# A change to a kernel

A Trainium2 kernel in raw Bass. Each change is traced through the code before it is run; then its result is given, and at the end why.

## The inputs

From the reference program:

~~~python
kernel_name = 'mk_early_fusion_d1_tok_img256_r4_c5a8d3'
~~~

The reference program's inputs, by name, type and shape:

~~~text
x: float32 [4, 64, 128, 64]
txt: float32 [4, 128, 64]
L0_tok_W: float32 [64, 1152]
L0_attn_W_in: float32 [128, 64]
L0_attn_conv_w: float32 [64, 1, 4]
L0_attn_conv_b: float32 [64]
L0_attn_W_bc: float32 [128, 64]
L0_attn_b_bc: float32 [128]
L0_attn_W_lam: float32 [64, 64]
L0_attn_b_lam: float32 [64]
L0_attn_A: float32 [64, 64]
L0_attn_W_out: float32 [64, 64]
L0_ffn_Wq_pk: float32 [64, 512]
L0_ffn_pk_keys: float32 [2, 64, 8, 32]
L0_ffn_Wq: float32 [64, 512]
L0_ffn_keys_table: float32 [32768, 64]
L0_ffn_values_table: float32 [32768, 64]
L0_ffn_Wo: float32 [512, 64]
~~~

## The kernel

This version passes the check below. Parts that the changes do not touch are left out, as marked.

~~~python
from contextlib import ExitStack
import numpy as np
import concourse.bass as bass
from concourse import mybir
F32 = mybir.dt.float32
BF16 = mybir.dt.bfloat16
U32 = mybir.dt.uint32
ALU = mybir.AluOpType
ACT = mybir.ActivationFunctionType
AX = mybir.AxisListType
P = 128
BATCH, CHANNELS, TIME, VARS = 4, 64, 128, 64
PATCH, STRIDE = 16, 8
PATCHES = TIME // STRIDE
FREQS = PATCH // 2 + 1
DIM = 64
TEXT = 128
TOKENS = VARS * PATCHES
LEN = TOKENS + TEXT
TILES = LEN // P
STATE = 64
TAPS = 4
PAIRS = STATE // 2
CHUNKS = 3
CH = LEN // CHUNKS
UNITS = CHUNKS * PAIRS
LAG = 4
HEAD_TICKS = PAIRS + LAG
SCAN_TICKS = UNITS + 2 * LAG
HEADS = 8
KEYS = 64
TOP = 16
FOLDED = TOP // 2
KEYDIM = 32
ROW = 2 * DIM
LIMITS = [TOP // (a + 1) for a in range(TOP)]
PLACES = [sum(LIMITS[:a]) for a in range(TOP)]
CANDS = sum(LIMITS)
LOWEST = float(np.finfo(np.float32).min)
MASKED = -1e30
LN_EPS = 1e-5
DECAY_EPS = 1e-6
NORMS = [("in", 0), ("out", 0), ("in", 1), ("in", 2), ("out", 1), ("out", 2)]
PARTS = 3
PICKS = 4
CREDIT = 2
RANK_STEPS = 25
TICKS = ((5, 5, 5, 4), (6, 6, 5, 0), (4, 4, 4, 4), (4, 4, 4, 4), (0, 0, 0, 0),
         (0, 4, 4, 4), (4, 4, 4, 3), (3, 3, 3, 0), (0, 0, 0, 0))
FOLLOWING = {
    (0, 1): [("front", 2, 0)], (0, 2): [("front", 2, 1)], (0, 3): [("front", 2, 2)], (1, 0): [("front", 2, 3)],
    (1, 2): [("out", 1, 0)], (1, 3): [("out", 1, 1), ("out", 1, 2)],
    (3, 3): [("out", 2, 0)], (4, 0): [("out", 2, 1), ("out", 2, 2)],
    (4, 1): [("tok", 0, 0)], (4, 2): [("tok", 1, 0)], (4, 3): [("front", 0, 0), ("front", 0, 1)],
    (5, 0): [("front", 0, 2), ("front", 0, 3)],
    (7, 2): [("out", 0, 0)], (7, 3): [("out", 0, 1), ("out", 0, 2)],
    (8, 0): [("front", 1, 0)], (8, 1): [("front", 1, 1)], (8, 2): [("front", 1, 2)], (8, 3): [("front", 1, 3)],
}
OWN = (("front", 2), ("out", 1), ("out", 2))
def attended(t, s):
    if s:
        return t, s - 1
    return (t - 1, HEADS // 2 - 1) if t else None
def stages(kind):
    if kind == "first":
        for half in range(2):
            yield "tok", half, 0
        for part in range(4):
            yield "front", 0, part
        yield "keys", 0, 0
        yield "ticks", 0, range(HEAD_TICKS)
        for part in range(3):
            yield "out", 0, part
        yield "sim", 0, 0
        for s in range(4):
            yield "rank", 0, s
        yield "sim", 1, 0
        for part in range(4):
            yield "front", 1, part
        yield "step", 0, (0, range(HEAD_TICKS, HEAD_TICKS + TICKS[0][0]))
        yield "query", 0, 0
        return
    ahead = kind == "turn"
    tick = HEAD_TICKS + TICKS[0][0]
    for t in range(TILES):
        for s in range(t == 0, HEADS // 2):
            n = TICKS[t][s] if ahead or tick < SCAN_TICKS else 0
            yield "step", t, (s, range(tick, tick + n))
            tick += n
            if s == 0:
                yield "finish", t - 1, 0
                yield "query", t, 0
            for stage in FOLLOWING.get((t, s), ()):
                if ahead or stage[:2] in OWN:
                    yield stage
        if ahead or t + 2 < TILES:
            yield "sim", t + 2, 0
    if ahead:
        yield "step", TILES, (0, range(tick, tick + TICKS[0][0]))
    else:
        yield "step", TILES - 1, (HEADS // 2, range(0))
    yield "finish", TILES - 1, 0
    if ahead:
        yield "query", TILES, 0
    yield "close", TILES - 1, 0
# ... lines 106 to 135 left out
    def __init__(self, sem, lists):
        self.sem = sem
        self.at = {kind: {key: i for i, key in enumerate(steps)} for kind, steps in lists.items()}
        self.first, self.turn = len(lists["first"]), len(lists["turn"])
    def before(self, kind, b, key):
        i = self.at[kind][key]
        return i if kind == "first" else b * self.turn + (self.first + i)
    def after(self, kind, b, key):
        i = self.at[kind][key] + 1 if key else 0
        return i if kind == "first" else b * self.turn + (self.first + i)
def program(nc, x, text, text_t, w_tok, dft, w_in, conv_w, conv_b, w_bc, b_bc, w_lam, b_lam, decay, w_out,
            w_qpk, keys, w_q, tables, w_o, ident_d, fold_d, causal_d, out):
    kinds = ("first", "turn", "last")
    with ExitStack() as ctx:
        def sb(name, shape, dt=F32):
            return ctx.enter_context(nc.sbuf_tensor(name, shape, dt))
        def ps(name, shape):
            return ctx.enter_context(nc.psum_tensor(name, shape, F32))
        def sem(name):
            return ctx.enter_context(nc.semaphore(name))
        wide = ps("wide", [P, 3, 512])
        small = ps("small", [P, 512])
        attn = ps("attn", [P, 512])
        bwide = ps("bwide", [P, 512])
        cwide = ps("cwide", [P, 512])
        ysum = ps("ysum", [P, 512])
        wide_flat = wide[:].rearrange("p a b -> p (a b)")
        ident = sb("ident", [P, P])
        fold = sb("fold", [P, DIM])
        causal = sb("causal", [P, P])
        dft_s = sb("dft_s", [2 * FREQS, PATCH])
        mean_w = sb("mean_w", [DIM, DIM])
        one_eps = sb("one_eps", [P, 1])
        ln_eps = sb("ln_eps", [P, 1])
        w_eff = sb("w_eff", [P, STRIDE, DIM])
        win = sb("win", [DIM, 3, DIM])
        cw = sb("cw", [P, TAPS])
        cb = sb("cb", [P, 1])
        wbc = sb("wbc", [DIM, P])
        bbc = sb("bbc", [P, 1])
        wlam = sb("wlam", [DIM, 2, DIM])
        blam = sb("blam", [P, 1])
        nblam = sb("nblam", [P, 1])
        wout = sb("wout", [P, DIM])[DIM:P, :]
        coef = sb("coef", [P, PAIRS])
        coef2 = sb("coef2", [P, PAIRS])
        wcomb = sb("wcomb", [DIM, 2 * HEADS * KEYS])
        wq = sb("wq", [DIM, HEADS * DIM])
        wo = sb("wo", [P, HEADS * DIM // P, DIM])
        head_base = sb("head_base", [P, HEADS], U32)
        place = sb("place", [P, CANDS], U32)
        h_both = sb("h_both", [P, LEN])
        h_t, h1_t = h_both[0:DIM, :], h_both[DIM:P, :]
        upad = sb("upad", [P, LEN + TAPS - 1])
        x_c = upad[0:DIM, TAPS - 1:]
        bc_f = sb("bc_f", [P, CH])
        bc_t = sb("bc_t", [P, PARTS, LEN], BF16)
        u_t = sb("u_t", [P, LEN])
        sig = sb("sig", [P, LEN])
        xn_gate = sb("xn_gate", [P, LEN])
        xn_t, gate = xn_gate[0:DIM, :], xn_gate[DIM:P, :]
        carry = sb("carry", [P, PAIRS])
        gy = sb("gy", [P, CH])[DIM:P, :]
        arena = sb("arena", [P, 12 * CH])
        x2 = arena[:, 0:64 * VARS].rearrange("p (t v) -> p t v", v=VARS)
        def ring(first, n):
            return [arena[:, (first + i) * CH:(first + i + 1) * CH] for i in range(n)]
        lam_r, v_r, z_r, hs_r, cy_r = ring(0, 3), ring(3, 3), ring(6, 2), ring(8, 2), ring(10, 2)
        xc, sq, rr = (sb(name, [DIM, CH])[:] for name in ("xc", "sq", "rr"))
        pick = [sb(f"pick{i}", [P, 2, DIM], BF16) for i in range(PICKS)]
        sims = sb("sims", [P, 2 * HEADS, KEYS])
        top_v = sb("top_v", [P, 2 * HEADS, TOP])
        top_i = sb("top_i", [P, 2 * HEADS, TOP], U32)
        idx1 = sb("idx1", [P, HEADS, TOP])
        cand = sb("cand", [P, HEADS, CANDS])
        cand_i = sb("cand_i", [P, HEADS, CANDS])
        best = sb("best", [P, HEADS, TOP])
        best_at = sb("best_at", [P, HEADS, TOP], U32)
        hot = sb("hot", [P, 2, TOP, CANDS])
# ... lines 215 to 220 left out
        rows = sb("rows", [P, HEADS, TOP, ROW])
# ... lines 222 to 239 left out
        def x_place(kind, half):
            return x2_late if kind == "first" and half else x2
# ... lines 242 to 250 left out
        wide_filled = Count(sem("wide_filled"), {k: wide_steps(k) for k in kinds})
        wide_drained = Count(sem("wide_drained"), {k: wide_steps(k) for k in kinds})
        small_filled = Count(sem("small_filled"), {k: small_steps(k, True) for k in kinds})
        small_drained = Count(sem("small_drained"), {k: small_steps(k, False) for k in kinds})
        squared = sem("squared")
        log_ready = sem("log_ready")
        inv_ready = sem("inv_ready")
        newton = sem("newton")
        normed = sem("normed")
        convolved = sem("convolved")
        u_copied = sem("u_copied")
        sig_exp = sem("sig_exp")
        bc_rounded = sem("bc_rounded")
        bc_rest = sem("bc_rest")
        sig_step = sem("sig_step")
        lam_ready = sem("lam_ready")
        lam2_ready = sem("lam2_ready")
        z_log = sem("z_log")
        picked = sem("picked")
        z_ready = sem("z_ready")
        b_ready = sem("b_ready")
        c_ready = sem("c_ready")
        bu_ready = sem("bu_ready")
        scaled = sem("scaled")
        scanned = sem("scanned")
        carried = sem("carried")
        cy_ready = sem("cy_ready")
        y_summed = sem("y_summed")
        gated = sem("gated")
        h1_copied = sem("h1_copied")
        rank_step = sem("rank_step")
# ... lines 282 to 306 left out
        ]
        def ring_free(eng, s, value):
            if not isinstance(value, int) or value > 0:
                eng.wait_ge(s, value)
        def plain(eng):
            eng.sem_inc(passed, 1)
        def norm_of(i, where, c):
            return len(NORMS) * i + NORMS.index((where, c))
        def cols_of(c):
            return slice(c * CH, (c + 1) * CH)
        def tick_batch(b, v):
            return (b, v) if v < SCAN_TICKS else (b + 1, v - SCAN_TICKS)
        def unit_at(v, behind):
            head = v < HEAD_TICKS
            u = v - behind - (0 if head else LAG)
            return u if (0 if head else PAIRS) <= u < (PAIRS if head else UNITS) else None
        block = ctx.enter_context(nc.Block())
        @block.sync
        def _(sync):
            for dst, src in ((dft_s[:], dft), (w18, w_tok)):
                sync.dma_start(dst, src).then_inc(fourier_in, 16)
            for dst, src in loads:
                sync.dma_start(dst, src).then_inc(weights_in, 16)
            def load_half(kind, b, i, half):
                lo = 64 * half
                place = x_place(kind, half)
                if half and kind != "first":
                    sync.wait_ge(wide_filled.sem, wide_filled.after(kind, b, ("tok", 0)))
                elif not half:
                    ring_free(sync, y_summed, UNITS * i)
                sync.dma_start(place[0:CHANNELS, :, :], x[i, :, lo:lo + 64, :]).then_inc(x_in[half], 16)
                if half == 0:
                    sync.dma_start(place[CHANNELS:P, :, :],
                                   x[i, :, STRIDE:STRIDE + 64, :]).then_inc(x_in[0], 16)
                    ring_free(sync, h1_copied, CHUNKS * i)
                    sync.dma_start(h_t[:, TOKENS:LEN], text_t[i]).then_inc(text_in, 16)
                else:
                    last = 64 - STRIDE
                    sync.dma_start(place[CHANNELS:P, 0:last, :],
                                   x[i, :, lo + STRIDE:TIME, :]).then_inc(x_in[1], 16)
                    sync.dma_start(place[CHANNELS:P, last:64, :],
                                   x[i, :, TIME - 1:TIME, :].broadcast_to([CHANNELS, STRIDE, VARS])
                                   ).then_inc(x_in[1], 16)
            def store(b, t):
                sync.wait_ge(out_ready, TILES * b + t + 1 + CREDIT)
                sync.dma_start(out[b, t * P:(t + 1) * P, :], out_s[:]).then_inc(stored, 16)
            sync.sem_inc(stored, 16 * CREDIT)
            for half in range(2):
                load_half("first", 0, 0, half)
            for b in range(BATCH - 1):
                for t in range(TILES):
                    if t in (3, 4):
                        load_half("turn", b, b + 1, t - 3)
                    store(b, t)
            for t in range(TILES):
                store(BATCH - 1, t)
            sync.wait_ge(stored, 16 * (TILES * BATCH + CREDIT))
        @block.gpsimd
        def _(pool):
            nc.gpsimd.iota(head_base[:], [[KEYS * KEYS, HEADS]], base=0,
                           channel_multiplier=0).then_inc(pos_ready, 1)
            nc.gpsimd.iota(place[:], [[1, CANDS]], base=0, channel_multiplier=0).then_inc(pos_ready, 1)
            pool.wait_ge(wide_filled.sem, wide_filled.after("first", 0, "wcomb"))
            pool.wait_ge(set_up, SETUP_STEPS)
            def gather(b):
                for t in range(TILES):
                    g = TILES * b + t
                    for h in range(HEADS):
                        pool.wait_ge(row_i_ready, HEADS // 2 * g + h // 2 + 1)
                        pool.wait_ge(rows_summed[h], g + CREDIT)
                        plain(pool)
                        for j in range(TOP):
                            at = h * TOP + j
                            nc.gpsimd.indirect_dma_start(
                                rows[:, h, j, :], None, tables,
                                bass.IndirectOffsetOnAxis(ap=row_i[:, t % 3, at:at + 1], axis=0),
                            ).then_inc(gathered[h], 16)
            for b in range(BATCH - 1):
                gather(b)
            gather(BATCH - 1)
        @block.scalar
        def _(act):
            nc.scalar.preload_act_table_set(EXP_AND_LN)
            act.wait_ge(weights_in, 16 * len(loads))
            act.wait_ge(set_up, 2)
            nc.scalar.activation(sp[1], sp[0], ACT.Exp).then_inc(spread, 1)
            act.wait_ge(wide_filled.sem, wide_filled.after("first", 0, "weff"))
            nc.scalar.copy(w_eff[:].rearrange("p k o -> p (k o)"), wide_flat[:, 0:512]).then_inc(wide_drained.sem, 1)
            act.wait_ge(set_up, SETUP_STEPS)
            def keys_copy():
                act.wait_ge(wide_filled.sem, wide_filled.after("first", 0, "wcomb"))
                nc.scalar.copy(wcomb[:], wide_flat[0:DIM, 0:1024]).then_inc(wide_drained.sem, 1)
            def full(kind, b, key):
                act.wait_ge(wide_filled.sem, wide_filled.after(kind, b, key))
            def inverse_root(kind, b, i, where, c):
                n = norm_of(i, where, c)
                full(kind, b, (where, c, "var"))
                nc.scalar.activation(sq, wide[0:DIM, 0, 0:CH], ACT.Ln, bias=ln_eps[0:DIM, :]).then_inc(log_ready, 1)
                act.wait_ge(log_ready, n + 1)
                nc.scalar.activation(sq, sq, ACT.Exp, scale=-0.5).then_inc(inv_ready, 1)
            def tok(kind, b, i, half):
                full(kind, b, ("tok", half))
                if half == 0:
                    ring_free(act, h1_copied, CHUNKS * i)
                dst = h_t[:, 0:TOKENS].rearrange("o (v n) -> o n v", n=PATCHES)[:, 8 * half:8 * half + 8, :]
                src = wide[0:DIM, 0, :].rearrange("o (n v) -> o n v", v=VARS)
                nc.scalar.copy(dst, src).then_inc(wide_drained.sem, 1)
            def front(kind, b, i, c, part):
                if part == 1:
                    inverse_root(kind, b, i, "in", c)
                elif part == 2:
                    full(kind, b, ("in", c, "proj"))
                    nc.scalar.copy(upad[:, TAPS - 1:][:, cols_of(c)], wide[:, 1, 0:CH]).then_inc(u_copied, 1)
                    nc.scalar.activation(gate[:, cols_of(c)], wide[DIM:P, 0, 0:CH], ACT.Gelu
                                         ).then_inc(wide_drained.sem, 1)
                    nc.scalar.preload_act_table_set(EXP_AND_LN)
                elif part == 3:
                    full(kind, b, ("in", c, "gates"))
                    nc.scalar.activation(sig[:, cols_of(c)], wide[:, 1, 0:CH], ACT.Exp, bias=nblam[:], scale=-1.0
                                         ).then_inc(sig_exp, 1)
                    nc.scalar.activation(bc_f[:], wide[:, 0, 0:CH], ACT.Identity, bias=bbc[:]
                                         ).then_inc(wide_drained.sem, 1)
                    act.wait_ge(wide_drained.sem, wide_drained.after(kind, b, ("in", c, "gates")))
                    nc.scalar.copy(bc_t[:, 0, cols_of(c)], bc_f[:]).then_inc(bc_rounded, 1)
                    act.wait_ge(bc_rest, 2 * (CHUNKS * i + c) + 1)
                    nc.scalar.copy(bc_t[:, 1, cols_of(c)], bc_f[:]).then_inc(bc_rounded, 1)
            def tick(i, v):
                u = unit_at(v, 0)
                if u is None:
                    return
                c, p = divmod(u, PAIRS)
                done = UNITS * i + u
                s = sig[:, c * CH:(c + 1) * CH]
                if p == 0:
                    act.wait_ge(sig_step, 2 * (CHUNKS * i + c) + 2)
                ring_free(act, c_ready, done - PICKS + 1)
                nc.scalar.copy(pick[u % PICKS][:], fold[:, 2 * p:2 * p + 2].unsqueeze(2).broadcast_to([P, 2, DIM])
                               ).then_inc(picked, 1)
                ring_free(act, scanned, done - 2)
                nc.scalar.activation(lam_r[u % 3], s, ACT.Exp, scale=coef[:, p:p + 1]).then_inc(lam_ready, 1)
                ring_free(act, scaled, done - 1)
                nc.scalar.activation(z_r[u % 2], s, ACT.Exp, scale=coef2[:, p:p + 1]).then_inc(lam2_ready, 1)
                act.wait_ge(lam2_ready, done + 1)
                nc.scalar.activation(z_r[u % 2], z_r[u % 2], ACT.Ln, bias=one_eps[:], scale=-1.0
                                     ).then_inc(z_log, 1)
                act.wait_ge(z_log, done + 1)
                nc.scalar.activation(z_r[u % 2], z_r[u % 2], ACT.Exp, scale=0.5).then_inc(z_ready, 1)
            def out_of_scan(kind, b, i, c, part):
                if part == 2:
                    inverse_root(kind, b, i, "out", c)
                    act.wait_ge(normed, norm_of(i, "out", c) + 1)
                    nc.scalar.copy(h1_t[:, cols_of(c)], h_t[:, cols_of(c)]).then_inc(h1_copied, 1)
            def query(kind, b, t):
                act.wait_ge(small_filled.sem, small_filled.after(kind, b, ("q", t)))
                nc.scalar.mul(q_t[:].rearrange("p a t -> p (a t)"), small[:], DIM ** -0.5
                              ).then_inc(small_drained.sem, 1)
                act.wait_ge(small_filled.sem, small_filled.after(kind, b, ("res", t)))
                act.wait_ge(out_ready, TILES * b + t - 1 + CREDIT)
                nc.scalar.copy(res[:, t % 3, :], small[:, 0:DIM]).then_inc(small_drained.sem, 1)
            def sim(kind, b, t, g):
                full(kind, b, ("sim", t))
                ring_free(act, rank_step, RANK_STEPS * g)
                nc.scalar.copy(sims[:].rearrange("p g k -> p (g k)"), wide_flat[:, 0:1024]
                               ).then_inc(wide_drained.sem, 1)
            def exponentials(g):
                act.wait_ge(shifted, g + 1)
                ring_free(act, weight_ready, g)
                nc.scalar.activation(expo[:], best[:], ACT.Exp).then_inc(expo_ready, 1)
            def exponential_row(g, t, h):
                act.wait_ge(max_ready, HEADS * g + h + 1)
                nc.scalar.activation(prob[:, 0:(t + 1) * P], wide_flat[:, 0:(t + 1) * P], ACT.Exp,
                                     bias=nmax[:, h:h + 1], accum_out=rsum[:, h:h + 1]
                                     ).then_inc(wide_drained.sem, 1)
            def turned_copy(kind, b, t, h):
                full(kind, b, ("turned", t, h))
                n = (t + 1) * P
                nc.scalar.copy(prob_t[:, 0:n], wide_flat[:, 0:n]).then_inc(wide_drained.sem, 1)
            def weigh(g, t, h):
                act.wait_ge(weight_ready, g + 1)
                act.wait_ge(gathered[h], 16 * TOP * (g + 1))
                for j in range(TOP):
                    last = nc.scalar.mul(rows[:, h, j, :], rows[:, h, j, :], weight[:, t % 3, h, j:j + 1])
                last.then_inc(weighted_odd, 1)
            def row_copy(g, t, h):
                act.wait_ge(rows_summed[h], g + 1 + CREDIT)
                nc.scalar.copy(vals[:, t % TILES, h, :], small[:, DIM:ROW])
                nc.scalar.copy(k_nat[:, h % 2, :], small[:, 0:DIM]).then_inc(small_drained.sem, 1)
# ... lines 494 to 498 left out
                def scan(k):
                    if k < len(ticks):
                        tick(*tick_batch(b, ticks[k]))
# ... lines 502 to 523 left out
            def finish(g):
                act.wait_ge(o_turned, g + 1)
                nc.scalar.copy(o_t[:].rearrange("p c t -> p (c t)"), attn[:]).then_inc(o_t_ready, 1)
            def turn(kind, b):
                for name, a, n in stages(kind):
                    i = b if kind == "first" or (name, a) in OWN else b + 1
                    if name == "keys":
                        keys_copy()
                    elif name == "tok":
                        tok(kind, b, i, a)
                    elif name == "front":
                        front(kind, b, i, a, n)
                    elif name == "ticks":
                        for v in n:
                            tick(0, v)
                    elif name == "out":
                        out_of_scan(kind, b, i, a, n)
                    elif name == "query":
                        query(kind, b, a)
                    elif name == "sim":
                        sim(kind, b, a, TILES * b + a)
                    elif name == "rank" and n == 3:
                        exponentials(0)
                    elif name == "step":
                        step(kind, b, a, *n)
                    elif name == "finish":
                        finish(TILES * b + a)
            turn("first", 0)
            for b in range(BATCH - 1):
                turn("turn", b)
            turn("last", BATCH - 1)
        @block.vector
        def _(dve):
            nc.vector.memset(mean_w[:], 1.0 / DIM)
            nc.vector.memset(upad[:, 0:TAPS - 1], 0.0)
            nc.vector.memset(one_eps[:], 1.0 + DECAY_EPS)
            nc.vector.memset(ln_eps[:], LN_EPS)
            dve.wait_ge(weights_in, 16 * len(loads))
            count = [0]
            def step(ins):
                count[0] += 1
                ins.then_inc(set_up, 1)
                dve.wait_ge(set_up, count[0])
# ... lines 567 to 584 left out
            def full(kind, b, key):
                dve.wait_ge(wide_filled.sem, wide_filled.after(kind, b, key))
            def centre(kind, b, i, where, c):
                full(kind, b, (where, c, "mean"))
                ring_free(dve, normed, norm_of(i, where, c))
                nc.vector.tensor_tensor(xc, h_t[:, cols_of(c)], wide[0:DIM, 0, 0:CH], ALU.subtract
                                        ).then_inc(wide_drained.sem, 1)
                dve.wait_ge(wide_drained.sem, wide_drained.after(kind, b, (where, c, "mean")))
                nc.vector.tensor_tensor(sq, xc, xc, ALU.mult).then_inc(squared, 1)
            def scale(kind, b, i, where, c, dst):
                n = norm_of(i, where, c)
                full(kind, b, (where, c, "var"))
                dve.wait_ge(inv_ready, n + 1)
                nc.vector.tensor_tensor(rr, sq, sq, ALU.mult).then_inc(newton, 1)
                dve.wait_ge(newton, 3 * n + 1)
                nc.vector.scalar_tensor_tensor(rr, wide[0:DIM, 0, 0:CH], LN_EPS, rr, ALU.add, ALU.mult
                                               ).then_inc(wide_drained.sem, 1)
                dve.wait_ge(wide_drained.sem, wide_drained.after(kind, b, (where, c, "var")))
                nc.vector.tensor_scalar(rr, rr, -0.5, 1.5, ALU.mult, ALU.add).then_inc(newton, 1)
                dve.wait_ge(newton, 3 * n + 2)
                nc.vector.tensor_tensor(rr, rr, sq, ALU.mult).then_inc(newton, 1)
                dve.wait_ge(newton, 3 * n + 3)
                nc.vector.tensor_tensor(dst, xc, rr, ALU.mult).then_inc(normed, 1)
            def front(kind, b, i, c, part):
                done = CHUNKS * i + c
# ... lines 610 to 614 left out
                elif part == 2:
                    dve.wait_ge(u_copied, done + 1)
                    lo = c * CH
                    nc.vector.tensor_scalar(u_t[:, cols], upad[:, lo:lo + CH], cw[:, 0:1], cb[:, 0:1],
                                            ALU.mult, ALU.add).then_inc(convolved, 1)
                    for k in range(1, TAPS):
                        dve.wait_ge(convolved, TAPS * done + k)
                        nc.vector.scalar_tensor_tensor(u_t[:, cols], upad[:, lo + k:lo + k + CH], cw[:, k:k + 1],
                                                       u_t[:, cols], ALU.mult, ALU.add).then_inc(convolved, 1)
                else:
                    dve.wait_ge(sig_exp, done + 1)
                    nc.vector.tensor_scalar(sig[:, cols], sig[:, cols], 1.0, None, ALU.add).then_inc(sig_step, 1)
                    dve.wait_ge(sig_step, 2 * done + 1)
                    nc.vector.reciprocal(sig[:, cols], sig[:, cols]).then_inc(sig_step, 1)
                    dve.wait_ge(bc_rounded, 2 * done + 1)
                    nc.vector.tensor_tensor(bc_f[:], bc_f[:], bc_t[:, 0, cols], ALU.subtract).then_inc(bc_rest, 1)
                    dve.wait_ge(bc_rounded, 2 * done + 2)
                    nc.vector.tensor_tensor(bc_t[:, 2, cols], bc_f[:], bc_t[:, 1, cols], ALU.subtract
                                            ).then_inc(bc_rest, 1)
                    dve.wait_ge(convolved, TAPS * done + TAPS)
                    plain(dve)
            def tick(i, v):
                u = unit_at(v, 1)
                if u is not None:
                    c = u // PAIRS
                    done = UNITS * i + u
                    dve.wait_ge(b_ready, done + 1)
                    ring_free(dve, scanned, done - 2)
                    nc.vector.tensor_tensor(v_r[u % 3], bwide[:, 0:CH], u_t[:, c * CH:(c + 1) * CH],
                                            ALU.mult).then_inc(bu_ready, 1)
                u = unit_at(v, 4)
                if u is not None:
                    p = u % PAIRS
                    done = UNITS * i + u
                    dve.wait_ge(scanned, done + 1)
                    nc.vector.tensor_copy(carry[:, p:p + 1], hs_r[u % 2][:, CH - 1:CH]).then_inc(carried, 1)
                    dve.wait_ge(c_ready, done + 1)
                    ring_free(dve, y_summed, done - 1)
                    nc.vector.tensor_tensor(cy_r[u % 2], hs_r[u % 2], cwide[:, 0:CH], ALU.mult
                                            ).then_inc(cy_ready, 1)
                u = unit_at(v, 2)
                if u is not None:
                    done = UNITS * i + u
                    dve.wait_ge(bu_ready, done + 1)
                    dve.wait_ge(z_ready, done + 1)
                    nc.vector.tensor_tensor(v_r[u % 3], z_r[u % 2], v_r[u % 3], ALU.mult).then_inc(scaled, 1)
                u = unit_at(v, 3)
                if u is not None:
                    c, p = divmod(u, PAIRS)
                    done = UNITS * i + u
                    dve.wait_ge(scaled, done + 1)
                    dve.wait_ge(lam_ready, done + 1)
                    start = 0.0
                    if c:
                        start = carry[:, p:p + 1]
                        dve.wait_ge(carried, UNITS * i + u - PAIRS + 1)
                    ring_free(dve, cy_ready, done - 1)
                    nc.vector.tensor_tensor_scan(hs_r[u % 2], lam_r[u % 3], v_r[u % 3], start,
                                                 ALU.mult, ALU.add).then_inc(scanned, 1)
            def out_of_scan(kind, b, i, c, part):
                cols = cols_of(c)
                if part == 0:
                    dve.wait_ge(y_summed, UNITS * i + (c + 1) * PAIRS)
                    nc.vector.tensor_tensor(gy, gate[:, cols], ysum[DIM:P, 0:CH], ALU.mult).then_inc(gated, 1)
                    dve.wait_ge(small_filled.sem, small_filled.after(kind, b, ("out", c)))
                    nc.vector.tensor_tensor(h_t[:, cols], h_t[:, cols], small[0:DIM, 0:CH], ALU.add
# ... lines 681 to 688 left out
                def after(ins):
                    count[0] += 1
                    ins.then_inc(rank_step, 1)
                    dve.wait_ge(rank_step, first + count[0])
                    plain(dve)
# ... lines 694 to 761 left out
            def rows_0(kind, b, t, g, after):
                row_numbers(t, (0,), after)
            def rows_1(kind, b, t, g, after):
                row_numbers(t, (1, 2), after)
            def rows_2(kind, b, t, g, after):
                row_numbers(t, (3,), after)
# ... lines 768 to 774 left out
            RANK_PIECES = (first_eight, next_eight, best_pairs, rows_0, rows_1, rows_2, softmax)
            RANK_AT = (0, 2, 6, 11, 14, 20, 23, 25)
# ... lines 777 to 779 left out
                def scan(k):
                    if k < len(ticks):
                        tick(*tick_batch(b, ticks[k]))
# ... lines 783 to 788 left out
                def halve(h):
                    dve.wait_ge((weighted_even, weighted_odd)[h % 2], HEADS // 2 * g + h // 2 + 1)
                    nc.vector.tensor_tensor(rows[:, h, 0:FOLDED, :], rows[:, h, 0:FOLDED, :],
                                            rows[:, h, FOLDED:TOP, :], ALU.add).then_inc(halved, 1)
# ... lines 793 to 815 left out
            def row_max(kind, b, t, h):
                full(kind, b, ("score", t, h))
                nc.vector.tensor_reduce(nmax[:, h:h + 1], wide_flat[:, 0:(t + 1) * P], AX.X, ALU.max,
                                        negate=True).then_inc(max_ready, 1)
# ... lines 820 to 827 left out
            def close(g, t):
                dve.wait_ge(fin_filled, g + 1)
                dve.wait_ge(stored, 16 * (g + CREDIT))
                nc.vector.tensor_tensor(out_s[:], res[:, t % 3, :], attn[:, 0:DIM], ALU.add).then_inc(out_ready, 1)
            def turn(kind, b):
                for name, a, n in stages(kind):
                    i = b if kind == "first" or (name, a) in OWN else b + 1
                    if name == "front":
                        front(kind, b, i, a, n)
                    elif name == "ticks":
                        for v in n:
                            tick(0, v)
                    elif name == "out":
                        out_of_scan(kind, b, i, a, n)
                    elif name == "rank":
                        for piece in (2 * n, 2 * n + 1)[:1 + (n < 3)]:
                            rank(kind, b, a, a, piece)
                    elif name == "step":
                        step(kind, b, a, *n)
                    elif name == "finish":
                        finish(TILES * b + a)
                    elif name == "close":
                        close(TILES * b + a, a)
# ... lines 851 to 857 left out
        def _(pe):
            pe.wait_ge(fourier_in, 16 * 2)
            for o in range(DIM):
                for late in range(2):
                    dst = wide_flat[CHANNELS * late:CHANNELS * late + CHANNELS, 0:512]
                    mm = nc.tensor.matmul(dst.rearrange("p (k o) -> p k o", o=DIM)[:, :, o], w18[:, o, :],
                                          dft_s[:, STRIDE * late:STRIDE * late + STRIDE], start=True, stop=True)
            mm.then_inc(wide_filled.sem, 1)
            pe.wait_ge(weights_in, 16 * len(loads))
            pe.wait_ge(set_up, 1)
            def free_wide(kind, b, key):
                pe.wait_ge(wide_drained.sem, wide_drained.before(kind, b, key))
                plain(pe)
            def fold_keys():
                free_wide("first", 0, "wcomb")
                for q in range(2 * HEADS):
                    mm = nc.tensor.matmul(wide_flat[0:DIM, q * KEYS:(q + 1) * KEYS], wqpk_s[:, q, :],
                                          keys_s[:, q, :], start=True, stop=True)
                mm.then_inc(wide_filled.sem, 1)
            def free_small(kind, b, key):
                pe.wait_ge(small_drained.sem, small_drained.before(kind, b, key))
                plain(pe)
            def project(bank, parts, lhs, rhs):
                return nc.tensor.matmul(wide[parts, bank, 0:CH], lhs, rhs, start=True, stop=True)
            def mean_of(kind, b, i, where, c):
                free_wide(kind, b, (where, c, "mean"))
                project(0, slice(0, DIM), mean_w[:], h_t[:, cols_of(c)]).then_inc(wide_filled.sem, 1)
            def variance_of(kind, b, i, where, c):
                pe.wait_ge(squared, norm_of(i, where, c) + 1)
                free_wide(kind, b, (where, c, "var"))
                project(0, slice(0, DIM), mean_w[:], sq).then_inc(wide_filled.sem, 1)
            def tok(kind, b, i, half):
                pe.wait_ge(x_in[half], (32 + 16 * half) * (i + 1))
                free_wide(kind, b, ("tok", half))
                for k in range(STRIDE):
                    mm = nc.tensor.matmul(wide[0:DIM, 0, :], w_eff[:, k, :], x_place(kind, half)[:, k:64:STRIDE, :],
                                          start=(k == 0), stop=(k == STRIDE - 1))
                mm.then_inc(wide_filled.sem, 1)
            def front(kind, b, i, c, part):
                cols = cols_of(c)
                if part == 0:
# ... lines 899 to 903 left out
                elif part == 2:
                    pe.wait_ge(normed, norm_of(i, "in", c) + 1)
                    free_wide(kind, b, ("in", c, "proj"))
                    project(0, slice(DIM, P), win[:, 0, :], x_c[:, cols])
                    project(1, slice(0, P), win[:, 1:3, :], x_c[:, cols]).then_inc(wide_filled.sem, 1)
                else:
                    pe.wait_ge(convolved, TAPS * (CHUNKS * i + c) + TAPS)
                    free_wide(kind, b, ("in", c, "gates"))
                    project(0, slice(0, P), wbc[:], u_t[0:DIM, cols])
                    project(1, slice(0, P), wlam[:], u_t[0:DIM, cols]).then_inc(wide_filled.sem, 1)
            def spread_state(dst, rows, u, c):
                for part in range(PARTS):
                    mm = nc.tensor.matmul(dst[:, 0:CH], pick[u % PICKS][rows, :, :].rearrange("p a b -> p (a b)"),
                                          bc_t[rows, part, c * CH:(c + 1) * CH], start=(part == 0),
                                          stop=(part == PARTS - 1))
                return mm
            def tick(i, v):
                u = unit_at(v, 0)
                if u is not None:
                    ring_free(pe, bu_ready, UNITS * i + u)
                    pe.wait_ge(picked, UNITS * i + u + 1)
                    if u % PAIRS == 0:
                        pe.wait_ge(bc_rest, 2 * (CHUNKS * i + u // PAIRS) + 2)
                    plain(pe)
                    spread_state(bwide, slice(0, STATE), u, u // PAIRS).then_inc(b_ready, 1)
                u = unit_at(v, 3)
                if u is not None:
                    ring_free(pe, cy_ready, UNITS * i + u)
                    plain(pe)
                    spread_state(cwide, slice(STATE, P), u, u // PAIRS).then_inc(c_ready, 1)
                u = unit_at(v, LAG)
                if u is not None:
                    c, p = divmod(u, PAIRS)
                    pe.wait_ge(cy_ready, UNITS * i + u + 1)
                    if p == 0:
                        ring_free(pe, gated, CHUNKS * i + c)
                    nc.tensor.matmul(ysum[DIM:P, 0:CH], fold[:], cy_r[u % 2], start=(p == 0),
                                     stop=(p == PAIRS - 1)).then_inc(y_summed, 1)
            def out_of_scan(kind, b, i, c, part):
                if part == 0:
                    pe.wait_ge(gated, CHUNKS * i + c + 1)
                    free_small(kind, b, ("out", c))
                    nc.tensor.matmul(small[0:DIM, 0:CH], wout, gy, start=True, stop=True
# ... lines 947 to 952 left out
            def query(kind, b, t):
# ... lines 954 to 956 left out
                for hp in range(HEADS // 2):
                    mm = nc.tensor.matmul(small[:, hp * P:(hp + 1) * P], wq[:, hp * P:(hp + 1) * P],
                                          xn_t[:, tile], start=True, stop=True)
                mm.then_inc(small_filled.sem, 1)
                pe.wait_ge(h1_copied, CHUNKS * b + t // 3 + 1)
                free_small(kind, b, ("res", t))
                nc.tensor.transpose(small[:, 0:DIM], h1_t[:, tile], ident[DIM:P, DIM:P]
                                    ).then_inc(small_filled.sem, 1)
            def sim(kind, b, t, i):
                pe.wait_ge(normed, norm_of(i, "out", t % TILES // 3) + 1)
                free_wide(kind, b, ("sim", t))
                for n in range(2):
                    mm = nc.tensor.matmul(wide[:, n, :], xn_t[:, (t % TILES) * P:(t % TILES + 1) * P],
                                          wcomb[:, n * 512:(n + 1) * 512], start=True, stop=True)
                mm.then_inc(wide_filled.sem, 1)
            def scores(kind, b, t, h):
                hp, half = h // 2, DIM * (h % 2)
# ... lines 974 to 981 left out
            def turned(kind, b, t, h):
                free_wide(kind, b, ("turned", t, h))
                for j in range(t + 1):
                    mm = nc.tensor.transpose(wide_flat[:, j * P:(j + 1) * P], prob[:, j * P:(j + 1) * P], ident[:])
                mm.then_inc(wide_filled.sem, 1)
# ... lines 987 to 1006 left out
                def scan(k):
                    if k < len(ticks):
                        tick(*tick_batch(b, ticks[k]))
# ... lines 1010 to 1045 left out
            def turn(kind, b):
                for name, a, n in stages(kind):
                    i = b if kind == "first" or (name, a) in OWN else b + 1
                    if name == "keys":
                        fold_keys()
                    elif name == "tok":
                        tok(kind, b, i, a)
                    elif name == "front":
                        front(kind, b, i, a, n)
                    elif name == "ticks":
                        for v in n:
                            tick(0, v)
                    elif name == "out":
                        out_of_scan(kind, b, i, a, n)
                    elif name == "query":
                        query(kind, b, a)
                    elif name == "sim":
                        sim(kind, b, a, b + a // TILES)
                    elif name == "step":
                        step(kind, b, a, *n)
                    elif name == "finish":
                        finish(TILES * b + a)
# ... lines 1068 to 1073 left out
EXP_AND_LN = "natural_log_exp_and_others"
SERIES = (17, 15, 13, 11, 9, 7, 5, 3)
SETUP_STEPS = 12 + len(SERIES)
def dft_table():
    angle = 2 * np.pi * np.arange(FREQS)[:, None] * np.arange(PATCH)[None, :] / PATCH
    return (np.concatenate([np.cos(angle), -np.sin(angle)]) / np.sqrt(PATCH)).astype(np.float32)
def kernel(**inputs):
# ... lines 1081 to 1084 left out
    arrays = {
# ... lines 1086 to 1105 left out
        "fold_d": np.tile(np.eye(DIM, dtype=np.float32), (2, 1)),
# ... lines 1107 to 1110 left out
    args = {k[3:]: nc.dram_tensor(k, v.shape, mybir.dt.from_np(v.dtype), kind="ExternalInput").ap()
            for k, v in arrays.items()}
    args["out"] = nc.dram_tensor("out", (BATCH, LEN, DIM), F32, kind="ExternalOutput").ap()
# ... lines 1114 to 1117 left out
~~~

## The check

Each version is built for the chip and then run in the instruction-level simulator with its race detector on. The run must end, and the outputs must be finite and agree with the reference within bounds. A version can fail by a data race, a semaphore race, a deadlock, NaN or inf, wrong values, a read of memory that it has not written, or a refusal by the build. The simulator fills memory that was never written with NaN and refuses most reads of bytes that still belong to an earlier tile.

## Change 1, to the kernel above

~~~diff
--- before.py
+++ after.py
@@ -41,8 +41,7 @@
 LN_EPS = 1e-5
 DECAY_EPS = 1e-6
 NORMS = [("in", 0), ("out", 0), ("in", 1), ("in", 2), ("out", 1), ("out", 2)]
-PARTS = 3
-PICKS = 4
+SPREAD = 3
 CREDIT = 2
 RANK_STEPS = 25
 TICKS = ((5, 5, 5, 4), (6, 6, 5, 0), (4, 4, 4, 4), (4, 4, 4, 4), (0, 0, 0, 0),
@@ -56,6 +55,7 @@
     (7, 2): [("out", 0, 0)], (7, 3): [("out", 0, 1), ("out", 0, 2)],
     (8, 0): [("front", 1, 0)], (8, 1): [("front", 1, 1)], (8, 2): [("front", 1, 2)], (8, 3): [("front", 1, 3)],
 }
+X_LOADS = ((3, 3), (4, 1))
 OWN = (("front", 2), ("out", 1), ("out", 2))
 def attended(t, s):
     if s:
@@ -156,15 +156,15 @@
         wide = ps("wide", [P, 3, 512])
         small = ps("small", [P, 512])
         attn = ps("attn", [P, 512])
-        bwide = ps("bwide", [P, 512])
-        cwide = ps("cwide", [P, 512])
         ysum = ps("ysum", [P, 512])
         wide_flat = wide[:].rearrange("p a b -> p (a b)")
+        bc_d = nc.dram_tensor("bc_rows", [2, P, CH], F32).ap()
         ident = sb("ident", [P, P])
         fold = sb("fold", [P, DIM])
         causal = sb("causal", [P, P])
         dft_s = sb("dft_s", [2 * FREQS, PATCH])
-        mean_w = sb("mean_w", [DIM, DIM])
+        mean_wout = sb("mean_wout", [P, DIM])
+        mean_w, wout = mean_wout[0:DIM, :], mean_wout[DIM:P, :]
         one_eps = sb("one_eps", [P, 1])
         ln_eps = sb("ln_eps", [P, 1])
         w_eff = sb("w_eff", [P, STRIDE, DIM])
@@ -176,7 +176,6 @@
         wlam = sb("wlam", [DIM, 2, DIM])
         blam = sb("blam", [P, 1])
         nblam = sb("nblam", [P, 1])
-        wout = sb("wout", [P, DIM])[DIM:P, :]
         coef = sb("coef", [P, PAIRS])
         coef2 = sb("coef2", [P, PAIRS])
         wcomb = sb("wcomb", [DIM, 2 * HEADS * KEYS])
@@ -189,7 +188,6 @@
         upad = sb("upad", [P, LEN + TAPS - 1])
         x_c = upad[0:DIM, TAPS - 1:]
         bc_f = sb("bc_f", [P, CH])
-        bc_t = sb("bc_t", [P, PARTS, LEN], BF16)
         u_t = sb("u_t", [P, LEN])
         sig = sb("sig", [P, LEN])
         xn_gate = sb("xn_gate", [P, LEN])
@@ -202,7 +200,8 @@
             return [arena[:, (first + i) * CH:(first + i + 1) * CH] for i in range(n)]
         lam_r, v_r, z_r, hs_r, cy_r = ring(0, 3), ring(3, 3), ring(6, 2), ring(8, 2), ring(10, 2)
         xc, sq, rr = (sb(name, [DIM, CH])[:] for name in ("xc", "sq", "rr"))
-        pick = [sb(f"pick{i}", [P, 2, DIM], BF16) for i in range(PICKS)]
+        b_ring = [sb(f"b_ring{i}", [P, CH])[:] for i in range(SPREAD)]
+        c_ring = [sb(f"c_ring{i}", [P, CH])[:] for i in range(SPREAD)]
         sims = sb("sims", [P, 2 * HEADS, KEYS])
         top_v = sb("top_v", [P, 2 * HEADS, TOP])
         top_i = sb("top_i", [P, 2 * HEADS, TOP], U32)
@@ -260,16 +259,14 @@
         convolved = sem("convolved")
         u_copied = sem("u_copied")
         sig_exp = sem("sig_exp")
-        bc_rounded = sem("bc_rounded")
-        bc_rest = sem("bc_rest")
+        bc_stored = sem("bc_stored")
+        b_in = [sem(f"b_in{i}") for i in range(SPREAD)]
+        c_in = [sem(f"c_in{i}") for i in range(SPREAD)]
         sig_step = sem("sig_step")
         lam_ready = sem("lam_ready")
         lam2_ready = sem("lam2_ready")
         z_log = sem("z_log")
-        picked = sem("picked")
         z_ready = sem("z_ready")
-        b_ready = sem("b_ready")
-        c_ready = sem("c_ready")
         bu_ready = sem("bu_ready")
         scaled = sem("scaled")
         scanned = sem("scanned")
@@ -350,16 +347,50 @@
             def store(b, t):
                 sync.wait_ge(out_ready, TILES * b + t + 1 + CREDIT)
                 sync.dma_start(out[b, t * P:(t + 1) * P, :], out_s[:]).then_inc(stored, 16)
+            def keep_rows(kind, b, n):
+                sync.wait_ge(wide_drained.sem, wide_drained.after(kind, b, ("in", n % CHUNKS, "gates")))
+                ring_free(sync, cy_ready, (n - 1) * PAIRS)
+                sync.dma_start(bc_d[n % 2], bc_f[:]).then_inc(bc_stored, 16)
+            def spread_rows(ring, landed, first, i, u):
+                n, p = CHUNKS * i + u // PAIRS, u % PAIRS
+                pair = bc_d[n % 2, first + 2 * p:first + 2 * p + 2, :]
+                sync.dma_start(ring[(UNITS * i + u) % SPREAD], pair.unsqueeze(1).broadcast_to([2, DIM, CH])
+                               ).then_inc(landed[(UNITS * i + u) % SPREAD], 16)
+            def tick(i, v):
+                first = v in (0, HEAD_TICKS)
+                for u in [unit_at(v, behind) for behind in ((0, -1, -2) if first else (-2,))]:
+                    if u is not None:
+                        sync.wait_ge(bc_stored, 16 * (CHUNKS * i + u // PAIRS + 1))
+                        ring_free(sync, bu_ready, UNITS * i + u - SPREAD + 1)
+                        spread_rows(b_ring, b_in, 0, i, u)
+                u = unit_at(v, 1)
+                if u is not None:
+                    ring_free(sync, cy_ready, UNITS * i + u - SPREAD + 1)
+                    spread_rows(c_ring, c_in, STATE, i, u)
+            def turn(kind, b):
+                for name, a, n in stages(kind):
+                    i = b if kind == "first" or (name, a) in OWN else b + 1
+                    if name == "front" and n == 3:
+                        keep_rows(kind, b, CHUNKS * i + a)
+                    elif name == "ticks":
+                        for v in n:
+                            tick(0, v)
+                    elif name == "step":
+                        for v in n[1]:
+                            tick(*tick_batch(b, v))
+                        if (a, n[0]) in X_LOADS and kind == "turn":
+                            load_half(kind, b, b + 1, X_LOADS.index((a, n[0])))
+                        if n[0] == 1 and a:
+                            store(b, a - 1)
+                    elif name == "close":
+                        store(b, a)
             sync.sem_inc(stored, 16 * CREDIT)
             for half in range(2):
                 load_half("first", 0, 0, half)
+            turn("first", 0)
             for b in range(BATCH - 1):
-                for t in range(TILES):
-                    if t in (3, 4):
-                        load_half("turn", b, b + 1, t - 3)
-                    store(b, t)
-            for t in range(TILES):
-                store(BATCH - 1, t)
+                turn("turn", b)
+            turn("last", BATCH - 1)
             sync.wait_ge(stored, 16 * (TILES * BATCH + CREDIT))
         @block.gpsimd
         def _(pool):
@@ -424,12 +455,9 @@
                     full(kind, b, ("in", c, "gates"))
                     nc.scalar.activation(sig[:, cols_of(c)], wide[:, 1, 0:CH], ACT.Exp, bias=nblam[:], scale=-1.0
                                          ).then_inc(sig_exp, 1)
+                    ring_free(act, bc_stored, 16 * (CHUNKS * i + c))
                     nc.scalar.activation(bc_f[:], wide[:, 0, 0:CH], ACT.Identity, bias=bbc[:]
                                          ).then_inc(wide_drained.sem, 1)
-                    act.wait_ge(wide_drained.sem, wide_drained.after(kind, b, ("in", c, "gates")))
-                    nc.scalar.copy(bc_t[:, 0, cols_of(c)], bc_f[:]).then_inc(bc_rounded, 1)
-                    act.wait_ge(bc_rest, 2 * (CHUNKS * i + c) + 1)
-                    nc.scalar.copy(bc_t[:, 1, cols_of(c)], bc_f[:]).then_inc(bc_rounded, 1)
             def tick(i, v):
                 u = unit_at(v, 0)
                 if u is None:
@@ -439,9 +467,6 @@
                 s = sig[:, c * CH:(c + 1) * CH]
                 if p == 0:
                     act.wait_ge(sig_step, 2 * (CHUNKS * i + c) + 2)
-                ring_free(act, c_ready, done - PICKS + 1)
-                nc.scalar.copy(pick[u % PICKS][:], fold[:, 2 * p:2 * p + 2].unsqueeze(2).broadcast_to([P, 2, DIM])
-                               ).then_inc(picked, 1)
                 ring_free(act, scanned, done - 2)
                 nc.scalar.activation(lam_r[u % 3], s, ACT.Exp, scale=coef[:, p:p + 1]).then_inc(lam_ready, 1)
                 ring_free(act, scaled, done - 1)
@@ -554,7 +579,7 @@
             turn("last", BATCH - 1)
         @block.vector
         def _(dve):
-            nc.vector.memset(mean_w[:], 1.0 / DIM)
+            nc.vector.memset(mean_w, 1.0 / DIM)
             nc.vector.memset(upad[:, 0:TAPS - 1], 0.0)
             nc.vector.memset(one_eps[:], 1.0 + DECAY_EPS)
             nc.vector.memset(ln_eps[:], LN_EPS)
@@ -626,11 +651,6 @@
                     nc.vector.tensor_scalar(sig[:, cols], sig[:, cols], 1.0, None, ALU.add).then_inc(sig_step, 1)
                     dve.wait_ge(sig_step, 2 * done + 1)
                     nc.vector.reciprocal(sig[:, cols], sig[:, cols]).then_inc(sig_step, 1)
-                    dve.wait_ge(bc_rounded, 2 * done + 1)
-                    nc.vector.tensor_tensor(bc_f[:], bc_f[:], bc_t[:, 0, cols], ALU.subtract).then_inc(bc_rest, 1)
-                    dve.wait_ge(bc_rounded, 2 * done + 2)
-                    nc.vector.tensor_tensor(bc_t[:, 2, cols], bc_f[:], bc_t[:, 1, cols], ALU.subtract
-                                            ).then_inc(bc_rest, 1)
                     dve.wait_ge(convolved, TAPS * done + TAPS)
                     plain(dve)
             def tick(i, v):
@@ -638,9 +658,9 @@
                 if u is not None:
                     c = u // PAIRS
                     done = UNITS * i + u
-                    dve.wait_ge(b_ready, done + 1)
+                    dve.wait_ge(b_in[done % SPREAD], 16 * (done // SPREAD + 1))
                     ring_free(dve, scanned, done - 2)
-                    nc.vector.tensor_tensor(v_r[u % 3], bwide[:, 0:CH], u_t[:, c * CH:(c + 1) * CH],
+                    nc.vector.tensor_tensor(v_r[u % 3], b_ring[done % SPREAD], u_t[:, c * CH:(c + 1) * CH],
                                             ALU.mult).then_inc(bu_ready, 1)
                 u = unit_at(v, 4)
                 if u is not None:
@@ -648,9 +668,9 @@
                     done = UNITS * i + u
                     dve.wait_ge(scanned, done + 1)
                     nc.vector.tensor_copy(carry[:, p:p + 1], hs_r[u % 2][:, CH - 1:CH]).then_inc(carried, 1)
-                    dve.wait_ge(c_ready, done + 1)
+                    dve.wait_ge(c_in[done % SPREAD], 16 * (done // SPREAD + 1))
                     ring_free(dve, y_summed, done - 1)
-                    nc.vector.tensor_tensor(cy_r[u % 2], hs_r[u % 2], cwide[:, 0:CH], ALU.mult
+                    nc.vector.tensor_tensor(cy_r[u % 2], hs_r[u % 2], c_ring[done % SPREAD], ALU.mult
                                             ).then_inc(cy_ready, 1)
                 u = unit_at(v, 2)
                 if u is not None:
@@ -881,11 +901,11 @@
                 return nc.tensor.matmul(wide[parts, bank, 0:CH], lhs, rhs, start=True, stop=True)
             def mean_of(kind, b, i, where, c):
                 free_wide(kind, b, (where, c, "mean"))
-                project(0, slice(0, DIM), mean_w[:], h_t[:, cols_of(c)]).then_inc(wide_filled.sem, 1)
+                project(0, slice(0, DIM), mean_w, h_t[:, cols_of(c)]).then_inc(wide_filled.sem, 1)
             def variance_of(kind, b, i, where, c):
                 pe.wait_ge(squared, norm_of(i, where, c) + 1)
                 free_wide(kind, b, (where, c, "var"))
-                project(0, slice(0, DIM), mean_w[:], sq).then_inc(wide_filled.sem, 1)
+                project(0, slice(0, DIM), mean_w, sq).then_inc(wide_filled.sem, 1)
             def tok(kind, b, i, half):
                 pe.wait_ge(x_in[half], (32 + 16 * half) * (i + 1))
                 free_wide(kind, b, ("tok", half))
@@ -911,26 +931,7 @@
                     free_wide(kind, b, ("in", c, "gates"))
                     project(0, slice(0, P), wbc[:], u_t[0:DIM, cols])
                     project(1, slice(0, P), wlam[:], u_t[0:DIM, cols]).then_inc(wide_filled.sem, 1)
-            def spread_state(dst, rows, u, c):
-                for part in range(PARTS):
-                    mm = nc.tensor.matmul(dst[:, 0:CH], pick[u % PICKS][rows, :, :].rearrange("p a b -> p (a b)"),
-                                          bc_t[rows, part, c * CH:(c + 1) * CH], start=(part == 0),
-                                          stop=(part == PARTS - 1))
-                return mm
             def tick(i, v):
-                u = unit_at(v, 0)
-                if u is not None:
-                    ring_free(pe, bu_ready, UNITS * i + u)
-                    pe.wait_ge(picked, UNITS * i + u + 1)
-                    if u % PAIRS == 0:
-                        pe.wait_ge(bc_rest, 2 * (CHUNKS * i + u // PAIRS) + 2)
-                    plain(pe)
-                    spread_state(bwide, slice(0, STATE), u, u // PAIRS).then_inc(b_ready, 1)
-                u = unit_at(v, 3)
-                if u is not None:
-                    ring_free(pe, cy_ready, UNITS * i + u)
-                    plain(pe)
-                    spread_state(cwide, slice(STATE, P), u, u // PAIRS).then_inc(c_ready, 1)
                 u = unit_at(v, LAG)
                 if u is not None:
                     c, p = divmod(u, PAIRS)
~~~

### Trace

1. The diff in order.
   - Constants: `PARTS`, `PICKS` go; `SPREAD = 3` and `X_LOADS` arrive.
   - Memory: PSUM `bwide`, `cwide` go and DRAM `bc_d` [2,128,384] arrives. `mean_w` and `wout` share `mean_wout`. `bc_t` and `pick` go; `b_ring`, `c_ring` (3 × [128,384] each) arrive.
   - Semaphores: `bc_rounded`, `bc_rest`, `picked`, `b_ready`, `c_ready` go; `bc_stored`, `b_in[3]`, `c_in[3]` arrive.
   - Sync: `keep_rows`, `spread_rows`, `tick`, `turn`; stores and x loads are moved.
   - Scalar: bf16 copies and picks go; a `bc_stored` wait arrives.
   - Vector: the split goes; ring operands and waits change; `memset(mean_w, ...)`.
   - Tensor: `mean_w` operands change; `spread_state` and its ticks go.

2. Constants by hand: LEN = 1152, CH = 384, PAIRS = 32, UNITS = 96, HEAD_TICKS = 36, SCAN_TICKS = 104, TILES = 9, CANDS = 50. All 96 units divide by SPREAD.

3. `mean_wout`: the memset covers partitions 0–63 and the `wout` load partitions 64–127. They are disjoint. As operands, `mean_w` meets `h_t` at partition 0 and `wout` meets `gy` at partition 64, as the Trainium skill's row-tile rule wants. The load list is left out, but the name `wout` is still an AP of the same shape, so a load through it writes the right bytes.

4. Do the DMA contents match the old spread? Old: column a*64+d selected state 2p+a, with `rows` 0–63 for B and 64–127 for C. New: `bc_d[n % 2, first+2p : first+2p+2]` becomes [2,1,384], then [2,64,384]; partition a*64+d gets row first+2p+a, with `first` 0 or 64. This matches, without rounding. The destination is [128,384] with equal element count and order. Whether the builder takes unequal ranks cannot be seen; the source may repeat elements, by the skill's DMA page.

5. `bc_f` lifetime. For n = 0, Scalar writes it and increments `wide_drained`; `keep_rows` waits `wide_drained.after(... "gates")` and issues the DMA. For n = 1, Scalar waits `bc_stored` ≥ 16 before overwriting; n = 5 waits 80. Therefore only one `bc_stored` DMA is in flight, because `keep_rows(n)` also waits for Scalar's write that follows `bc_stored` ≥ 16n. The shared-semaphore warning for two DMAs in flight does not apply.

6. `bc_d` slots. `keep_rows(n)` overwrites the half used by chunk n-2 and waits `cy_ready` ≥ (n-1)*32. For n = 2 that is 32: every C tile of chunk 0 has been awaited and consumed, and B was consumed earlier by the same Vector chain. n = 0 and 1 need no wait. For n = 5 it is 128, chunks 0–3. Reads wait `bc_stored` ≥ 16(n+1). Closed.

7. Ring slots. B unit U waits `bu_ready` ≥ U-2, so unit U-3, the same slot, has been multiplied, and Vector had awaited its full load before that. U = 0,1,2 wait nothing; U = 3 waits 1; U = 95 waits 93. The consumer waits `b_in[U % 3]` ≥ 16*(U//3+1): U = 3 needs 32, U = 95 needs slot 2 at 512. Each semaphore has one load in flight. C uses `cy_ready` alike.

8. Is every unit loaded? At v = 0 units 0,1,2; v = 1 unit 3; v = 29 unit 31; v = 30–35 none. At v = 36 units 32,33,34; v = 37 gives 37+2-4 = 35; v = 97 gives 95. C: v = 1 gives 0, v = 32 gives 31, v = 37 gives 32, v = 100 gives 95. All appear once, in order.

9. Can the loads deadlock against Vector? At sync tick v, B of v+2 needs the multiply of v-1, which Vector does at its tick v using a load issued at sync tick v-3. C of v-1 then needs `cy` of v-4, also Vector tick v, using C issued at v-3. There is no cycle. At v = 36, B of 34 needs `bu_ready` ≥ 32, met by the head.

10. Is `keep_rows` ahead of its readers? In a turn, ticks are 41–45, 46–50, 51–54 (t = 0), 55–60 at (1,0), 61–66 at (1,1). Unit 64 is prefetched at v = 66, and front 2 part 3 follows (1,0), so it is ahead. The scan reaches 104 at (3,3). Front 0 part 3 follows (5,0) and v = 0 starts at (5,1). Front 1 part 3 follows (8,3) and v = 36 starts in step 9. The `cy_ready` waits of 64 at (5,0) and 96 at (8,3) are already due.

11. x loads. After (3,3) the wait `y_summed` ≥ 96(b+1) is due from v = 103. The text load waits `h1_copied` ≥ 3(b+1), produced after (4,0), where no tick needs the sync queue. Half 1 at (4,1) waits for `tok` 0, queued right after step (4,1), and now precedes `store(b, 3)`. Could tile 3's store be needed for `tok` 0? Closing tile 3 needs only tiles up to 2 stored (`stored` ≥ 16(g+CREDIT), with 32 pre-credited); tile 4's close is the first that needs store 3. No cycle shows.

12. Stores: `store(b, a-1)` at (a,1) for a = 1..8, then `store(b, 8)` at close; nine in all, in the last turn too. Does Vector close tile a-1 within its step (a,1)? Those lines of `step` are left out. With the finish of t-1 queued after (t,0), nothing printed contradicts it. If it were much later, the two-unit prefetch would run dry.

13. Waits removed. Arena reuse: Vector's `v_r` write formerly had `b_ready` behind it. It now rests on the norm and `u_copied` waits of front 0, which follow the `tok` matmuls that read `x2`; the Tensor engine completes in order. Scalar's `lam_r` write follows `sig_step`, itself after the gates matmul. `ysum` keeps `cy_ready` and `gated`. `bc_f` has no Vector user left.

14. Space: out go 6912 + 1024 + 256 bytes, in come 9216, so SBUF grows by 1024 bytes per partition. The total cannot be formed with allocations left out. PSUM shrinks by two banks. Semaphores grow by two. The new multiplies read SBUF tensors that all start at partition 0, so no cross-quadrant inputs appear.

15. Weighing: no fault follows from the printed lines. The riskiest new access is the `keep_rows` overwrite of `bc_d[n % 2]`, closed by `ring_free(sync, cy_ready, (n - 1) * PAIRS)`. Residual risks are the hidden close position, the SBUF total and the unequal-rank DMA. The forecast is a pass.

Verdict before the run: it passes the check (chance of passing: 80 in 100).

### Result

The version passed the check. It also gave the right result on a Trainium2 chip.

## Why change 1 passed

A near version deadlocked:

~~~text
DeadlockException: Deadlock detected!
simulate(): machine quiescent with 47 timeline(s) still parked — deadlock:
  core 0 I-18058: parked on SemWait { wait: SyncWait { sync_type: semaphore, id: 135, ant_name: Some("scanned"), wait_mode: sem_ge_imm, wait_value: Some(85), wait_reg: None }, receive_overhead_ns: 8 }
  core 0 I-28049: parked on SemWait { wait: SyncWait { sync_type: semaphore, id: 124, ant_name: Some("b_in2"), wait_mode: sem_ge_imm, wait_value: Some(464), wait_reg: None }, receive_overhead_ns: 11 }
[cut]
~~~

From that version to this one:

~~~diff
--- before.py
+++ after.py
@@ -56,4 +56,5 @@
     (8, 0): [("front", 1, 0)], (8, 1): [("front", 1, 1)], (8, 2): [("front", 1, 2)], (8, 3): [("front", 1, 3)],
 }
+X_LOADS = ((3, 3), (4, 1))
 OWN = (("front", 2), ("out", 1), ("out", 2))
 def attended(t, s):
@@ -376,8 +377,8 @@
                             tick(0, v)
                     elif name == "step":
-                        if n[0] == 0 and a in (3, 4) and kind == "turn":
-                            load_half(kind, b, b + 1, a - 3)
                         for v in n[1]:
                             tick(*tick_batch(b, v))
+                        if (a, n[0]) in X_LOADS and kind == "turn":
+                            load_half(kind, b, b + 1, X_LOADS.index((a, n[0])))
                         if n[0] == 1 and a:
                             store(b, a - 1)
~~~

The easiest place to break is the next batch's x load, because sync now issues both that load and the `b_ring`/`c_ring` loads, in program order. `load_half` for half 0 waits `ring_free(sync, y_summed, UNITS * i)`, which is 96 for the second batch. Unit 95 must therefore be summed, and its B and C rows come from sync itself.

In a turn, tile 2 ends with v = 87 and tile 3 covers 88 to 103. The near version called `load_half` at (3, 0), before that step's ticks. By then sync had issued B only up to unit 87 + 2 - 4 = 85. The message shows a wait for `b_in2` at 464 = 16 * 29, which is unit 86 (86 % 3 = 2, 86 // 3 + 1 = 29), whose load sync would issue at v = 88. The other line, `scanned` at 85, is likely Scalar's wait before writing `lam_r` for unit 87. Sync's own wait is not in the printed part of the message.

`X_LOADS = ((3, 3), (4, 1))` and the call after the tick loop put half 0 behind v = 103. The last B load (v = 97) and last C load (v = 100) are then already issued. Half 1 sits at (4, 1), beside the stage that issues `tok` 0.

The deciding rule comes from the code: a wait on one queue must not need work queued behind it. The old kernel had no ring loads on sync.

The trace in hindsight. The forecast was right. Step 11 decided it: it placed the `y_summed` wait after (3,3), and with step 8's last loads at v = 97 and v = 100 nothing needed by that wait stays behind it. Step 11 did not say what an earlier place would do. Step 15 ranked the `bc_d[n % 2]` overwrite as riskiest; step 6 closes that one.

Step 3 rested on the left-out load list, step 12 on left-out lines of `step`, and step 14 could not form the SBUF total. The result settles that the build takes the unequal-rank DMA of step 4, that the space suffices, and that the hidden close position causes no deadlock.

To carry over. When per-tick loads move onto a DMA-issuing queue that already carries blocking waits, check for each such wait which unit it needs and that the loads for that unit stand earlier on the same queue.
